# A change to a kernel

A Trainium2 kernel in raw Bass. Each change is traced through the code before it is run; then its result is given, and at the end why.

## The inputs

The reference program's inputs, by name, type and shape:

~~~text
x: float32 [16, 256, 32, 32]
L0_conv_Wp: float32 [768, 256]
L0_conv_bp: float32 [768]
L0_conv_Wo: float32 [256, 256]
L0_conv_bo: float32 [256]
L1_conv_norm_w: float32 [256]
L1_conv_norm_b: float32 [256]
L1_conv_qkv_w: float32 [768, 256]
L1_conv_proj_w: float32 [256, 256]
L1_conv_proj_b: float32 [256]
~~~

## The kernel

This version passes the check below. Parts that the changes do not touch are left out, as marked.

~~~python
import numpy as np
import concourse.bass as bass
import concourse.mybir as mybir
from contextlib import ExitStack
F32 = mybir.dt.float32
F32R = mybir.dt.float32r
ALU = mybir.AluOpType
ACT = mybir.ActivationFunctionType
AX = mybir.AxisListType
P = 128
B, C, HW = 16, 256, 32 * 32
HEADS, D = 4, 64
CC = C // P
JT = HW // P
HALF = 512
IT = HALF // P
# ... lines 17 to 21 left out
LEAD = 6
LAG = 2
PRO, BODY, LAST = "prologue", "body", "last"
LOOPS = B - 1
def heads(*hs):
    return [("H", h, c) for h in hs for c in range(2)]
L1_UNITS = [("L", 0, 1), ("L", 0, 0)]
REST_UNITS = [("H", 2, 1)] + heads(3)
NEXT_TILES = [(REST_UNITS[i // IT], i % IT) for i in range(LEAD)]
def tiles_of(units, gen):
    return [(u, it, gen) for u in units for it in range(IT)]
# ... lines 33 to 44 stand in the diff
        {10: ["O1a"], 13: ["O1b"], 16: ["s0", "s1"], 17: ["m0", "m1", "h0", "h1"]}),
}
def make_slots(kind):
    first_units = heads(0, 1) + [("H", 2, 0)]
    units = {PRO: first_units, BODY: REST_UNITS + first_units + L1_UNITS, LAST: REST_UNITS + L1_UNITS}[kind]
    lead_in, gap, fill, stat, do = SCHEDULE[kind]
# ... lines 51 to 55 left out
    slots = []
# ... lines 57 to 59 left out
        slots.append(dict(tile=t, score=ahead, fill=fill.get(s), stat=stat.get(s),
                          do=do.get(s, [])))
    return slots
SLOTS = {k: make_slots(k) for k in (PRO, BODY, LAST)}
# ... lines 64 to 68 left out
def finished(slots, s):
    return [slots[k]["tile"][0] for k in value_slots(slots, s) if slots[k]["tile"][1] == IT - 1]
def ring_order(kind):
    out = []
    for sl in SLOTS[kind]:
        out += [sl["fill"]] if sl["fill"] else []
        out += [sl["score"]] if sl["score"] else []
    return out
def softmax_tile(kind, s):
# ... lines 78 to 91 stand in the diff
    u, it, _ = slots[k]["tile"]
    return [(u, 2 * it), (u, 2 * it + 1)]
def order_of(pick):
    return {k: pick(k) for k in (PRO, BODY, LAST)}
def done_fills(kind, skip=()):
    return [sl["fill"] for sl in SLOTS[kind] if sl["fill"] and sl["fill"] not in skip]
def tasks(kind, names):
    return [d for sl in SLOTS[kind] for d in sl["do"] if d in names]
NEXT_X = ("y0", "y1")
NO_HI = ("W0", "W1")
ORDER = {
    "ring_full": order_of(ring_order),
    "t_full": order_of(lambda k: per_slot(k, lambda sl, s: jts(sl, s) if sl[s]["tile"] else [])),
# ... lines 105 to 112 stand in the diff
    "acc_done": order_of(lambda k: per_slot(k, finished)),
    "split_hi": order_of(lambda k: tasks(k, ("x0", "x1", "y0", "y1", "VS", "O0", "O1a", "O1b", "h0", "h1"))),
    "split_lo": order_of(lambda k: tasks(k, ("x0", "x1", "y0", "y1", "O0", "O1a", "O1b", "h0", "h1"))),
    "v3_lo": order_of(lambda k: tasks(k, ("VS",))),
    "h_done": order_of(lambda k: tasks(k, ("m0", "m1"))),
    "stats_done": order_of(lambda k: tasks(k, ("s0", "s1"))),
    "stat_full": order_of(lambda k: [sl["stat"] for sl in SLOTS[k] if sl["stat"]]),
    "stat_taken": order_of(lambda k: [sl["stat"] for sl in SLOTS[k] if sl["stat"]]),
    "affine_done": order_of(lambda k: ["affine"] if k != PRO else []),
}
assert len(ORDER["ring_full"][BODY]) % 2 == 0
class At:
    def __init__(self, kind, n):
        self.kind, self.n = kind, n
    def base(self, name):
        o = ORDER[name]
        if self.kind == PRO:
            return 0
        if self.kind == BODY:
            return self.n * len(o[BODY]) + len(o[PRO])
        return LOOPS * len(o[BODY]) + len(o[PRO]) - len([k for k in o[BODY] if k in NEXT_X])
    def back(self, name, key):
        before = [BODY] if self.kind == LAST else [PRO, BODY]
# ... lines 136 to 138 left out
    def of(self, name, key, previous=False):
        if previous:
            return self.base(name) - self.back(name, key)
        order = ORDER[name][self.kind]
        if self.kind == BODY and isinstance(self.n, int):
            order = [k for k in order if k not in NEXT_X]
        return self.base(name) + order.index(key) + 1
    def of_tile(self, name, tile):
# ... lines 147 to 152 stand in the diff
def build_program(nc, x, Wp, bp, Wo, bo, norm_w, norm_b, qkv_w, proj_w, proj_b, out):
    x_t = x.rearrange("b (cc p) h w -> b cc p (h w)", p=P)
    out_t = out.rearrange("b (cc p) h w -> b cc p (h w)", p=P)
    ctx = ExitStack()
    with ctx:
        def sb(name, shape, dt=F32):
            return ctx.enter_context(nc.sbuf_tensor(name, shape, dt))
        def sem(name):
            return ctx.enter_context(nc.semaphore(name))
        x_stage = sb("x_stage", [P, HW])
        resid = sb("resid", [P, CC, HW])
        chan_hi = sb("chan_hi", [P, CC, HW], F32R)
        chan_lo = sb("chan_lo", [P, CC, HW], F32R)
        q_st = sb("q_st", [P, HEADS, HW], F32R)
# ... lines 167 to 169 left out
        probs = sb("probs", [P, 2 * IT, HW])
        pt_hi = sb("pt_hi", [P, 4, HALF], F32R)
        pt_lo = sb("pt_lo", [P, 4, HALF], F32R)
        o_f = sb("o_f", [P, CC, HW])
# ... lines 174 to 179 left out
        wo_hi = sb("wo_hi", [P, CC, C], F32R)
        wo_lo = sb("wo_lo", [P, CC, C], F32R)
        a_hi = sb("a_hi", [P, CC, C], F32R)
        a_lo = sb("a_lo", [P, CC, C], F32R)
        b_hi = sb("b_hi", [P, CC, C], F32R)
        b_lo = sb("b_lo", [P, CC, C], F32R)
        bias0 = sb("bias0", [P, 3, CC])
        vecs = sb("vecs", [P, 4, CC])
        ident = sb("ident", [P, P])
        gmean = sb("gmean", [P, P])
# ... lines 190 to 195 stand in the diff
        varp = sb("varp", [P, CC])
        mhalf = sb("mhalf", [P, CC])
        rstd = sb("rstd", [P, CC])
        ga = sb("ga", [P, CC])
        gam = sb("gam", [P, CC])
        gb = sb("gb", [P, CC])
        raw_wp = probs[:, 0:2, :].rearrange("p a (b c) -> p (a b) c", c=C)
        raw_wo = probs[:, 2, 0:2 * C].rearrange("p (a c) -> p a c", c=C)
# ... lines 204 to 216 stand in the diff
        stats_done, affine_done = S["stats_done"], S["affine_done"]
        thi_done, tlo_done = sem("thi_done"), sem("tlo_done")
        chain = sem("chain")
        x_loaded, resid_loaded = sem("x_loaded"), sem("resid_loaded")
        k_dup = [sem("k_dup0"), sem("k_dup1")]
        q_moved = [sem("q_moved0"), sem("q_moved1")]
        stored = sem("stored")
        wp_loaded, w_loaded, vec_loaded, const_made, bias_scaled = sem("wp_loaded"), sem("w_loaded"), sem("vec_loaded"), sem("const_made"), sem("bias_scaled")
        K_COPIES, Q_COPIES = 6, 3
        CHAIN = 3
# ... lines 227 to 232 stand in the diff
            return o_f[:, 1, :] if name in ("x1", "h0") else x_stage[:, :]
        def lower_q(pair):
            return x_stage[:, :] if pair == 1 else o_f[:, 0, :]
        def stage_tasks(sl, kind, n):
            return [d for d in sl["do"] if not (final_pass(kind, n) and d in NEXT_X)]
        def attention_part(name):
            half = "ab".find(name[2:]) if name[2:] else None
            return int(name[1]), slice(0, HW) if half is None else slice(half * HALF, (half + 1) * HALF)
        def image_passes(kind, n):
            return 0 if kind == PRO else n if kind == BODY else LOOPS
        def x_loads(kind, n, name):
            if name[0] == "x":
                return 16 * CC
            image = 1 if kind == PRO else n + 2
# ... lines 247 to 249 left out
        def sp_part(sp, kind, n):
            at = At(kind, n)
            def load_x(image, cc):
                sp.dma_start(x_stage[:, :], x_t[image, cc]).then_inc(x_loaded, 16)
            low, high = slice(0, D), slice(D, 2 * D)
            def copy(dst, src, done):
                sp.dma_start(dst, src).then_inc(done, 16)
            def duplicate_k(pair):
                sp.wait_ge(lo_done, at.of("lo_done", f"K{pair}"))
                even, odd, done = 2 * pair, 2 * pair + 1, projections(kind, n) * K_COPIES * 16
                for k in (k_hh, k_ll):
                    for half in (low, high):
                        copy(k[half, odd, :].bitcast(F32), k[high, even, :].bitcast(F32), k_dup[pair])
                sp.wait_ge(k_dup[pair], done - 2 * 16)
                for k in (k_hh, k_ll):
                    copy(k[high, even, :].bitcast(F32), k[low, even, :].bitcast(F32), k_dup[pair])
            def stack_q(pair):
                lower = lower_q(pair)
                sp.wait_ge(lo_done, at.of("lo_done", f"Q{pair}"))
                even, odd, done = 2 * pair, 2 * pair + 1, projections(kind, n) * Q_COPIES * 16
                copy(q_st[low, odd, :].bitcast(F32), q_st[high, even, :].bitcast(F32), q_moved[pair])
                copy(q_st[high, odd, :].bitcast(F32), lower[high, :], q_moved[pair])
                sp.wait_ge(q_moved[pair], done - 16)
                copy(q_st[high, even, :].bitcast(F32), lower[low, :], q_moved[pair])
            def load_residual(image):
                sp.wait_ge(stored, (image * 4 + 1) * 16)
                for cc in range(CC):
                    sp.dma_start(resid[:, cc, :], x_t[image, cc]).then_inc(resid_loaded, 16)
            if kind == PRO:
                sp.sem_inc(stored, 16)
                wp_v = Wp.rearrange("(pr hh t d) c -> hh d t pr c", pr=2, hh=2, t=3)
                for hh in range(2):
                    for t in range(3):
                        sp.dma_start(raw_wp[D * hh:D * hh + D, 2 * t:2 * t + 2, :], wp_v[hh, :, t]).then_inc(wp_loaded, 16)
                for cc in range(CC):
                    sp.dma_start((x_stage[:, :], o_f[:, 1, :])[cc], x_t[0, cc]).then_inc(x_loaded, 16)
                bp_v = bp.rearrange("(pr hh t d) -> hh d t pr", pr=2, hh=2, t=3)
                for hh in range(2):
                    for t in range(3):
                        sp.dma_start(bias0[D * hh:D * hh + D, t, :], bp_v[hh, :, t],
                                     allow_slow_non_contiguous=True).then_inc(vec_loaded, 16)
                for i, v in enumerate((bo, norm_w, norm_b, proj_b)):
                    sp.dma_start(vecs[:, i, :], v.rearrange("(a p) -> p a", p=P),
                                 allow_slow_non_contiguous=True).then_inc(vec_loaded, 16)
# ... lines 294 to 325 stand in the diff
            slots = SLOTS[kind]
            ring_keys = ORDER["ring_full"][kind]
            def products(dst, terms, start=True, stop=True):
                for i, (lhs, rhs) in enumerate(terms):
                    last = nc.tensor.matmul(dst, lhs, rhs, start=start and i == 0,
                                            stop=stop and i == len(terms) - 1)
                return last
            def take_ring(key):
                i = ring_keys.index(key)
                if i >= 2:
                    old, previous = ring_keys[i - 2], False
                elif kind == PRO:
                    return ring[at.ring_buffer(key)]
                else:
                    old, previous = ORDER["ring_full"][BODY][i - 2], True
                if isinstance(old, str):
                    pe.wait_ge(lo_done, at.of("lo_done", old))
                elif previous and old[:2] == NEXT_TILES[-1]:
                    pe.wait_ge(exp_done, at.of("exp_done", (*old[:2], 0)))
                else:
                    pe.wait_ge(exp_done, at.of("exp_done", old, previous))
                return ring[at.ring_buffer(key)]
            def scores(tile):
# ... lines 349 to 351 left out
                if layer == "H":
                    if c == 0 and it == 0 and h % 2 == 0:
                        pe.wait_ge(lo_done, at.of("lo_done", f"K{h // 2}"))
                        pe.wait_ge(k_dup[h // 2], projections(kind, n) * K_COPIES * 16)
                        pe.wait_ge(q_moved[h // 2], projections(kind, n) * Q_COPIES * 16)
# ... lines 357 to 360 left out
                else:
                    if tile[0] == L1_UNITS[0] and it == 0:
                        pe.wait_ge(lo_done, at.of("lo_done", "g1"))
# ... lines 364 to 368 left out
                last.then_inc(ring_full, 1)
            def by_channel(dst, w_hi, w_lo, a_h, a_l):
                for j in range(2):
                    cols = slice(j * HALF, (j + 1) * HALF)
# ... lines 373 to 383 left out
            def filler(name):
# ... lines 385 to 404 left out
                elif name == "w5":
                    pe.wait_ge(lo_done, at.of("lo_done", "w3"))
# ... lines 407 to 409 left out
                elif name[0] in "QK":
                    t, pair = "QK".index(name[0]), int(name[1])
                    if kind == PRO:
                        pe.wait_ge(lo_done, at.of("lo_done", "w1"))
                        pe.wait_ge(split_hi, at.of("split_hi", "x1"))
                        pe.wait_ge(split_lo, at.of("split_lo", "x1"))
                    elif name == "K0":
                        pe.wait_ge(split_hi, at.base("split_hi"))
                        pe.wait_ge(split_lo, at.base("split_lo"))
                    cols = slice(pair * P, (pair + 1) * P)
# ... lines 420 to 424 left out
                elif name[0] == "W":
                    pe.wait_ge(split_hi, at.of("split_hi", "O1b"))
                    pe.wait_ge(split_lo, at.of("split_lo", "O1b"))
                    cols = slice(int(name[1]) * P, (int(name[1]) + 1) * P)
                    last = by_channel(dst, [wo_hi[:, cc, cols] for cc in range(CC)],
                                      [wo_lo[:, cc, cols] for cc in range(CC)], og_hi, og_lo)
                elif name[0] == "g":
                    pe.wait_ge(split_hi, at.of("split_hi", "h1"))
                    pe.wait_ge(split_lo, at.of("split_lo", "h1"))
                    cols = slice(int(name[1]) * P, (int(name[1]) + 1) * P)
                    last = by_channel(dst, [a_hi[:, cc, cols] for cc in range(CC)],
                                      [a_lo[:, cc, cols] for cc in range(CC)], chan_hi, chan_lo)
                else:
                    last = by_token(dst, "ab".index(name[1]), [b_hi[:, cc, :] for cc in range(CC)],
# ... lines 439 to 444 stand in the diff
                    moving = csum[:, :]
                else:
                    if kind == BODY:
                        pe.wait_ge(acc_done, at.of("acc_done", ("H", 0, 0)))
                    pe.wait_ge(stats_done, at.of("stats_done", "s1"))
                    moving = spread[:, :]
                products(acc[1 if name == "G1" else 0][:, 0:CC], [(gmean[:, :], moving)]).then_inc(stat_full, 1)
# ... lines 452 to 458 stand in the diff
                        pe.wait_ge(tlo_done, at.base("t_full") + i - 1)
                    for q in range(IT):
                        last = nc.tensor.transpose(tbank[jt % 2][:, q * P:(q + 1) * P],
                                                   probs[:, buf(u, q), jt * P:(jt + 1) * P], ident[:, :])
                    last.then_inc(t_full, 1)
            def values(s):
                order = ORDER["acc_done"][kind]
                for u, jt in jts(slots, s):
                    i = ORDER["t_full"][kind].index((u, jt))
                    first, final = jt == 0, jt == JT - 1
                    if first:
                        k = order.index(u)
                        if u[0] == "L":
                            pe.wait_ge(acc_done, at.base("acc_done") + k)
                        elif kind != PRO and k < 2:
                            pe.wait_ge(acc_done, at.base("acc_done"))
                        elif k >= 2:
# ... lines 476 to 483 stand in the diff
                            pe.wait_ge(v3_lo, at.base("v3_lo"))
                        if u == L1_UNITS[0]:
                            pe.wait_ge(lo_done, at.of("lo_done", "vb"))
                    pe.wait_ge(thi_done, at.base("t_full") + i + 1)
                    hi, lo = pt_hi[:, jt % 4, :], pt_lo[:, jt % 4, :]
                    if u[0] == "H":
                        v = v_st[:, u[1], jt, :]
                        nc.tensor.matmul(acc[u[2]][:, :], v, hi, start=first, stop=False)
                        pe.wait_ge(tlo_done, at.base("t_full") + i + 1)
                        last = nc.tensor.matmul(acc[u[2]][:, :], v, lo, start=False, stop=final)
                    else:
# ... lines 495 to 498 left out
                        pe.wait_ge(tlo_done, at.base("t_full") + i + 1)
# ... lines 500 to 520 left out
        def act_part(act, kind, n):
            at = At(kind, n)
            slots = SLOTS[kind]
            def upper(dst, src, **kw):
                return nc.scalar.activation(dst, src, ACT.Identity, **kw)
            def exponent(tile):
                u, it, _ = tile
                act.wait_ge(max_done, at.of("max_done", tile))
                free_probs(act, at, tile)
                b = buf(u, it)
                nc.scalar.activation(probs[:, b, :], ring[ring_of(at, tile)][:, :], ACT.Exp, bias=negmax[:, b:b + 1],
                                     accum_out=den[:, b:b + 1]).then_inc(exp_done, 1)
            def fill_hi(name):
                src = ring[at.ring_buffer(name)]
                act.wait_ge(ring_full, at.of("ring_full", name))
# ... lines 536 to 547 left out
                elif name[0] in "QK":
                    t, pair = "QK".index(name[0]), int(name[1])
                    dst = (q_st, k_hh)[t]
                    if kind == PRO:
                        if name == "K0":
                            act.wait_ge(vec_loaded, 10 * 16)
# ... lines 554 to 557 left out
                    else:
                        if pair == 0:
                            act.wait_ge(ring_full, at.base("ring_full") - ring_back(at, (("H", 1, 1), IT - 1, 0)))
                        else:
                            act.wait_ge(ring_full, at.of("ring_full", (("H", 3, 1), IT - 1, 0)))
# ... lines 563 to 565 left out
                elif name[0] == "V":
                    half = "ab".index(name[1])
                    if kind != PRO:
                        act.wait_ge(pv_done, at.of("pv_done", (("H", 2, 1), JT - 1)))
# ... lines 570 to 574 left out
                    if name == "Va":
                        act.wait_ge(split_lo, at.of("split_lo", "x1") if kind == PRO else at.base("split_lo"))
# ... lines 577 to 584 left out
            def task(name):
                if name[0] in "xy":
                    cc = int(name[1])
                    if name == "y0":
                        act.wait_ge(ring_full, at.of("ring_full", "K1" if kind == PRO else
                                                     (L1_UNITS[1], IT - 1, 0)))
                    act.wait_ge(x_loaded, x_loads(kind, n, name))
                    upper(chan_hi[:, cc, :], stage_of(name)).then_inc(split_hi, 1)
                elif name == "VS":
                    if kind == BODY:
                        act.wait_ge(pv_done, at.of("pv_done", (("H", 3, 1), JT - 1)))
                    act.wait_ge(hi_done, at.of("hi_done", "Vb"))
                    upper(v_st[:, HEADS - 1, :, 0:D],
# ... lines 598 to 608 stand in the diff
                    m = int(name[1])
                    act.wait_ge(stat_taken, at.of("stat_taken", "G1"))
                    if m == 1:
                        act.wait_ge(stats_done, at.of("stats_done", "s0"))
                    nc.scalar.activation(o_f[:, 1, :], resid[:, m, :], ACT.Square, bias=ngm[:, m:m + 1],
                                         accum_out=spread[:, m:m + 1]).then_inc(stats_done, 1)
                elif name in ("h0", "h1"):
                    cc = int(name[1])
                    act.wait_ge(h_done, at.of("h_done", f"m{cc}"))
                    if kind == BODY and cc == 0:
                        act.wait_ge(ring_full, at.of("ring_full", "K1"))
                    upper(chan_hi[:, cc, :], stage_of(name)).then_inc(split_hi, 1)
            def take_lower(u):
# ... lines 622 to 625 left out
                if h == 0 and c == 0:
                    act.wait_ge(q_moved[0], projections(kind, n) * Q_COPIES * 16)
                if h == 2 and c == 0 and kind == BODY:
                    act.wait_ge(split_lo, at.of("split_lo", "h1"))
                nc.scalar.activation(o_f[D * (h % 2):D * (h % 2) + D, h // 2, c * HALF:(c + 1) * HALF],
                                     acc[c][D:2 * D, :], ACT.Identity).then_inc(acc_lower, 1)
            for s, sl in enumerate(slots):
# ... lines 633 to 636 left out
                if sl["tile"]:
                    for u, jt in jts(slots, s):
                        i = ORDER["t_full"][kind].index((u, jt))
                        act.wait_ge(t_full, at.base("t_full") + i + 1)
                        if i >= 4 or kind != PRO:
                            act.wait_ge(pv_done, at.base("t_full") + i + 1 - 4)
# ... lines 643 to 652 left out
        def dve_part(dve, kind, n):
            at = At(kind, n)
            slots = SLOTS[kind]
# ... lines 656 to 661 left out
            def fill_lo(name):
                src = ring[at.ring_buffer(name)]
                if name in NO_HI:
                    dve.wait_ge(ring_full, at.of("ring_full", name))
# ... lines 666 to 672 left out
                elif name == "w2":
                    last = lower(wo_lo[:, :, :], src[:, 0:2 * C].rearrange("p (t c) -> p t c", t=2), wo_hi[:, :, :])
                elif name == "w3":
                    last = nc.vector.memset(mhalf[:, :], -0.5)
                elif name == "w4":
                    last = lower(a_lo[:, :, :], src[:, 0:2 * C].rearrange("p (t c) -> p t c", t=2), a_hi[:, :, :],
                                 scale=L1_SCALE)
                elif name == "w5":
                    last = lower(b_lo[:, :, :], src[:, 0:2 * C].rearrange("p (t c) -> p t c", t=2), b_hi[:, :, :])
                elif name[0] == "Q":
# ... lines 683 to 690 stand in the diff
                    if kind == PRO and pair == 0:
                        dve.wait_ge(vec_loaded, 10 * 16)
                    last = lower(k_ll[:, 2 * pair, :], src[:, :], k_hh[:, 2 * pair, :], bias=bias0[:, 1, pair:pair + 1])
                elif name[0] == "V":
                    half = "ab".index(name[1])
                    jt = slice(half * JT // 2, (half + 1) * JT // 2)
                    view = src[:, :].rearrange("p (j h d) -> p j h d", h=HEADS, d=D)
                    for h in range(HEADS - 1):
                        last = lower(v_st[:, h, jt, D:2 * D], view[:, :, h, :], v_st[:, h, jt, 0:D])
                elif name[0] == "W":
                    m = int(name[1])
                    dve.wait_ge(resid_loaded, (image_passes(kind, n) + 1) * CC * 16)
                    last = nc.vector.scalar_tensor_tensor(resid[:, m, :], src[:, :], vecs[:, 0, m:m + 1],
                                                          resid[:, m, :], ALU.add, ALU.add,
                                                          accum_out=csum[:, m:m + 1])
                elif name[0] == "g":
                    last = lower(og_lo[:, int(name[1]), :], src[:, :], og_hi[:, int(name[1]), :])
                else:
                    half = "ab".index(name[1])
                    jt = slice(half * JT // 2, (half + 1) * JT // 2)
# ... lines 711 to 719 stand in the diff
            def task(name):
                if name == "VS":
                    dve.wait_ge(split_hi, at.of("split_hi", "VS"))
                    stage = x_stage[:, 0:JT * D].rearrange("p (j d) -> p j d", d=D)
                    lower(v_st[:, HEADS - 1, :, D:2 * D], stage, v_st[:, HEADS - 1, :, 0:D]).then_inc(v3_lo, 1)
                elif name in ("m0", "m1"):
                    cc = int(name[1])
                    if cc == 1:
                        if kind == BODY:
                            dve.wait_ge(q_moved[1], projections(kind, n) * Q_COPIES * 16)
                    else:
                        dve.wait_ge(affine_done, at.of("affine_done", "affine"))
                    nc.vector.tensor_scalar(stage_of(f"h{cc}"), resid[:, cc, :], ga[:, cc:cc + 1], gb[:, cc:cc + 1],
                                            ALU.mult, ALU.add).then_inc(h_done, 1)
            def take_result(u):
# ... lines 735 to 748 stand in the diff
            for s, sl in enumerate(slots):
                tile = softmax_tile(kind, s)
                if tile:
                    b = buf(*tile[:2])
# ... lines 753 to 763 stand in the diff
                for u in done if urgent else []:
                    take_result(u)
                if sl["stat"]:
                    take_stat(sl["stat"])
                if sl["tile"]:
                    for u, jt in jts(slots, s):
                        i = ORDER["t_full"][kind].index((u, jt))
                        dve.wait_ge(thi_done, at.base("t_full") + i + 1)
                        lower(pt_lo[:, jt % 4, :], tbank[jt % 2][:, :], pt_hi[:, jt % 4, :]).then_inc(tlo_done, 1)
                for u in [] if urgent else done:
                    take_result(u)
                if sl["fill"]:
# ... lines 776 to 781 stand in the diff
            if kind == PRO:
                pool.memset(ident[:, :], 0.0).then_inc(const_made, 1)
                pool.memset(gmean[:, :], 1.0 / (GSIZE * HW)).then_inc(const_made, 1)
                pool.wait_ge(const_made, 2)
                pool.affine_select(out=ident[:, :], in_=ident[:, :], compare_op=ALU.not_equal, fill=1.0, base=0,
                                   pattern=[[-1, P]], channel_multiplier=1).then_inc(const_made, 1)
                g = gmean[:, :].rearrange("p (g c) -> p g c", c=GSIZE)
                pool.affine_select(out=g, in_=g, compare_op=ALU.is_ge, fill=0.0, base=0,
                                   pattern=[[-GSIZE, P // GSIZE], [0, GSIZE]], channel_multiplier=1).then_inc(const_made, 1)
# ... lines 791 to 806 stand in the diff
                        pool.tensor_tensor(dst[:, :], a[:, :], b[:, :], op).then_inc(
                            chain if i < CHAIN else affine_done, 1)
                for name in stage_tasks(sl, kind, n):
                    if name[0] in "xyOh":
                        if name[0] == "O":
                            cc, cols = attention_part(name)
                            hi, lo, src = og_hi, og_lo, o_f[:, cc, cols]
# ... lines 814 to 820 stand in the diff
            before = [BODY] if at.kind == LAST else [PRO, BODY]
            found = {len(ORDER["ring_full"][k]) - ORDER["ring_full"][k].index(key) - 1
                     for k in before if key in ORDER["ring_full"][k]}
            return min(found)
        def ring_value(at, tile):
            if tile in ORDER["ring_full"][at.kind]:
                return at.of("ring_full", tile)
            return at.of("ring_full", (tile[0], tile[1], 1), previous=True)
        def ring_of(at, tile):
            if tile in ORDER["ring_full"][at.kind]:
                return at.ring_buffer(tile)
            first = 0 if at.kind == PRO else len(ORDER["ring_full"][PRO])
            return (first - 1 - at.back("ring_full", (tile[0], tile[1], 1))) % 2
        def free_probs(act, at, tile):
            done = ORDER["t_full"][at.kind]
            u, it, gen = tile
# ... lines 837 to 845 left out
            elif at.kind != PRO:
                act.wait_ge(t_full, at.base("t_full") + (k + 1) * JT)
# ... lines 848 to 889 left out
~~~

## The check

Each version is built for the chip and then run in the instruction-level simulator with its race detector on. The run must end, and the outputs must be finite and agree with the reference within bounds. A version can fail by a data race, a semaphore race, a deadlock, NaN or inf, wrong values, a read of memory that it has not written, or a refusal by the build. The simulator fills memory that was never written with NaN and refuses most reads of bytes that still belong to an earlier tile.

## Change 1, to the kernel above

~~~diff
--- before.py
+++ after.py
@@ -33,12 +33,12 @@
 SCHEDULE = {
     PRO: (9 + LEAD, None,
         {0: "w0", 1: "w1", 2: "w2", 3: "K0", 4: "Q0", 5: "w3", 6: "w4", 7: "w5", 8: "Va", 9: "Vb", 14: "Q1", 16: "K1"},
-        {},
+        {10: "bo"},
         {0: ["x0", "x1"], 13: ["VS"], 20: ["y0"], 24: ["y1"], 33: ["O0"]}),
     BODY: (0, None,
         {0: "K0", 1: "Q0", 7: "Va", 9: "Vb", 15: "W0", 16: "W1", 18: "Q1", 19: "K1", 22: "g0", 23: "g1", 26: "va", 30: "vb"},
         {17: "G1", 19: "G2"},
-        {9: ["O1a"], 13: ["O1b"], 15: ["VS"], 17: ["s0"], 18: ["s1"], 19: ["m0", "h0"], 20: ["m1", "h1"], 34: ["y0"], 37: ["y1"], 38: ["O0"]}),
+        {10: ["O1a"], 14: ["O1b"], 15: ["VS"], 17: ["s0"], 18: ["s1"], 19: ["m0", "h0"], 20: ["m1", "h1"], 34: ["y0"], 37: ["y1"], 38: ["O0"]}),
     LAST: (0, (12, 14),
         {14: "W0", 15: "W1", 18: "g0", 19: "g1", 20: "va", 22: "vb"},
         {16: "G1", 17: "G2"},
@@ -78,14 +78,10 @@
     if s == 0:
         return None if kind == PRO else (*NEXT_TILES[-1], 0)
     return SLOTS[kind][s - 1]["score"]
-def norm_tile(kind, s):
-    if s == 0:
-        return None if kind == PRO else (*NEXT_TILES[-2], 0)
-    return softmax_tile(kind, s - 1)
 def softmax_order(kind):
     return [t for t in (softmax_tile(kind, s) for s in range(len(SLOTS[kind]))) if t]
-def norm_order(kind):
-    return [t for t in (norm_tile(kind, s) for s in range(len(SLOTS[kind]))) if t]
+def rden_units(kind):
+    return [(t[0], t[2]) for t in softmax_order(kind) if t[1] == IT - 1]
 def per_slot(kind, of):
     return [x for s in range(len(SLOTS[kind])) for x in of(SLOTS[kind], s)]
 def jts(slots, k):
@@ -105,8 +101,11 @@
     "pv_done": order_of(lambda k: per_slot(k, lambda sl, s: [j for v in value_slots(sl, s) for j in jts(sl, v)])),
     "max_done": order_of(softmax_order),
     "exp_done": order_of(softmax_order),
-    "rden_done": order_of(norm_order),
-    "norm_done": order_of(norm_order),
+    "rden_unit": order_of(lambda k: rden_units(k)),
+    "row_back0": order_of(lambda k: [r for r in rden_units(k) if r[0][2] == 0]),
+    "row_back1": order_of(lambda k: [r for r in rden_units(k) if r[0][2] == 1]),
+    "o_scaled": order_of(lambda k: [u for u in per_slot(k, finished) if u[0] == "H"]),
+    "part_done": order_of(lambda k: [(u, m) for u in per_slot(k, finished) if u[0] == "L" for m in range(CC)]),
     "hi_done": order_of(lambda k: done_fills(k, NO_HI)),
     "lo_done": order_of(done_fills),
     "acc_lower": order_of(lambda k: [u for u in per_slot(k, finished) if u[0] == "H"]),
@@ -147,6 +146,10 @@
         if tile in ORDER[name][self.kind]:
             return self.of(name, tile)
         return self.of(name, (tile[0], tile[1], 1), previous=True)
+    def of_unit(self, name, u):
+        if (u, 0) in ORDER[name][self.kind]:
+            return self.of(name, (u, 0))
+        return self.of(name, (u, 1), previous=True)
     def ring_buffer(self, key):
         first = 0 if self.kind == PRO else len(ORDER["ring_full"][PRO])
         return (first + ORDER["ring_full"][self.kind].index(key)) % 2
@@ -190,6 +193,7 @@
         negmax = sb("negmax", [P, 2 * IT])
         den = sb("den", [P, 2 * IT])
         rden = sb("rden", [P, 2 * IT])
+        rden_row = sb("rden_row", [P, HALF])
         csum = sb("csum", [P, CC])
         ngm = sb("ngm", [P, CC])
         spread = sb("spread", [P, CC])
@@ -204,13 +208,15 @@
         raw_pj = probs[:, 2, 2 * C:4 * C].rearrange("p (a c) -> p a c", c=C)
         raw_l1 = probs[:, 3:5, :].rearrange("p a (b c) -> p (a b) c", c=C)
         pj_t = probs[:, 5, 0:2 * C].rearrange("p (a c) -> p a c", c=C)
+        rows = nc.dram_tensor("rden_rows", [2, HALF], F32, kind="Internal").ap()
         ring = [ctx.enter_context(nc.psum_tensor(f"ring{i}", [P, HW], F32)) for i in range(2)]
         tbank = [ctx.enter_context(nc.psum_tensor(f"tbank{i}", [P, HALF], F32)) for i in range(2)]
         acc = [ctx.enter_context(nc.psum_tensor(f"acc{i}", [P, HALF], F32)) for i in range(2)]
         S = {name: sem(name) for name in ORDER}
         ring_full, t_full, pv_done = S["ring_full"], S["t_full"], S["pv_done"]
-        max_done, exp_done, rden_done = S["max_done"], S["exp_done"], S["rden_done"]
-        norm_done = S["norm_done"]
+        max_done, exp_done, rden_unit = S["max_done"], S["exp_done"], S["rden_unit"]
+        row_back, row_sent = (S["row_back0"], S["row_back1"]), sem("row_sent")
+        o_scaled, part_done = S["o_scaled"], S["part_done"]
         hi_done, lo_done, acc_lower, acc_done = S["hi_done"], S["lo_done"], S["acc_lower"], S["acc_done"]
         split_hi, split_lo, v3_lo, h_done = S["split_hi"], S["split_lo"], S["v3_lo"], S["h_done"]
         stat_full, stat_taken = S["stat_full"], S["stat_taken"]
@@ -227,6 +233,14 @@
         block = ctx.enter_context(nc.Block())
         def buf(unit, it):
             return unit[2] * IT + it
+        def row_of(kind, u):
+            if u[2] == 1:
+                return rden_row[:, :]
+            if u in (("H", 3, 0), ("H", 0, 0)):
+                return resid[:, 0, 0:HALF] if kind == PRO else x_stage[:, HALF:HW]
+            return q_st[:, 1, 0:HALF].bitcast(F32)
+        def row_rows(u):
+            return slice(0, P) if u[0] == "L" else slice(D * (u[1] % 2), D * (u[1] % 2) + D)
         def final_pass(kind, n):
             return kind == BODY and isinstance(n, int)
         def stage_of(name):
@@ -294,32 +308,73 @@
                 sp.dma_start(raw_wo, Wo.rearrange("(a p) c -> p a c", p=P)).then_inc(w_loaded, 16)
                 sp.dma_start(raw_pj, proj_w.rearrange("(a p) c -> p a c", p=P)).then_inc(w_loaded, 16)
                 sp.dma_start(raw_l1[:, 0:6, :], qkv_w.rearrange("(a p) c -> p a c", p=P)).then_inc(w_loaded, 16)
-            if kind == LAST:
-                load_residual(B - 1)
-            else:
+            def spread_row(u, gen=0, reuse=None):
+                sp.wait_ge(rden_unit, at.of("rden_unit", (u, gen)))
+                row, cols = rows[u[2]].rearrange("(t p) -> p t", p=P), u[2] * IT
+                sp.dma_start(row[:, 0:2], rden[:, cols:cols + 2], allow_slow_non_contiguous=True).then_inc(row_sent, 16)
+                if reuse:
+                    sp.wait_ge(S[reuse[0]], at.of(*reuse))
+                sp.dma_start(row[:, 2:4], rden[:, cols + 2:cols + 4], allow_slow_non_contiguous=True).then_inc(row_sent, 16)
+                sp.wait_ge(row_sent, 32 * at.of("rden_unit", (u, gen)))
+                part = row_rows(u)
+                sp.dma_start(row_of(kind, u)[part, :], rows[u[2]:u[2] + 1].to_broadcast([part.stop - part.start, HALF])
+                             ).then_inc(row_back[u[2]], 16)
+            def store(u):
+                sp.wait_ge(acc_done, at.of("acc_done", u))
+                cols = slice(u[2] * HALF, u[2] * HALF + HALF)
+                image = n if kind == BODY else B - 1
+                for cc in range(CC):
+                    sp.dma_start(out_t[image, cc, :, cols], resid[:, cc, cols]).then_inc(stored, 16)
+            another = kind != LAST and not final_pass(kind, n)
+            image = 1 if kind == PRO else n + 2
+            H21, H30, H31, H00, H01, H10, H11, H20 = REST_UNITS + heads(0, 1) + [("H", 2, 0)]
+            if kind == PRO:
                 duplicate_k(0)
                 stack_q(0)
-                if kind == BODY:
-                    load_residual(n)
+                spread_row(H00)
                 stack_q(1)
                 duplicate_k(1)
-            if kind != LAST and not final_pass(kind, n):
-                image = 1 if kind == PRO else n + 2
-                if kind == PRO:
-                    sp.wait_ge(q_moved[1], Q_COPIES * 16)
-                else:
-                    sp.wait_ge(split_lo, at.of("split_lo", "h1"))
-                load_x(image, 0)
+                if another:
+                    load_x(image, 0)
+                spread_row(H01)
+                spread_row(H10, reuse=("ring_full", (H11, IT - 1, 0)))
                 sp.wait_ge(split_lo, at.of("split_lo", "y0"))
                 load_x(image, 1)
-            if kind != PRO:
-                image = n if kind == BODY else B - 1
-                for u in L1_UNITS:
-                    sp.wait_ge(acc_done, at.of("acc_done", u))
-                    cols = slice(u[2] * HALF, u[2] * HALF + HALF)
-                    for cc in range(CC):
-                        sp.dma_start(out_t[image, cc, :, cols], resid[:, cc, cols]).then_inc(stored, 16)
-            if kind == LAST:
+                spread_row(H11, reuse=("o_scaled", H01))
+                spread_row(H20, reuse=("o_scaled", H10))
+                spread_row(H21, 1, reuse=("o_scaled", H11))
+            elif kind == BODY:
+                duplicate_k(0)
+                stack_q(0)
+                spread_row(H30)
+                load_residual(n)
+                spread_row(H31, reuse=("o_scaled", H21))
+                spread_row(H00, reuse=("o_scaled", H30))
+                spread_row(H01, reuse=("o_scaled", H31))
+                stack_q(1)
+                duplicate_k(1)
+                spread_row(H10, reuse=("ring_full", (H11, IT - 1, 0)))
+                if another:
+                    sp.wait_ge(split_lo, at.of("split_lo", "h1"))
+                    load_x(image, 0)
+                spread_row(H11, reuse=("o_scaled", H01))
+                spread_row(H20, reuse=("o_scaled", H10))
+                spread_row(L1_UNITS[0], reuse=("o_scaled", H11))
+                if another:
+                    sp.wait_ge(split_lo, at.of("split_lo", "y0"))
+                    load_x(image, 1)
+                spread_row(L1_UNITS[1], reuse=("o_scaled", H20))
+                store(L1_UNITS[0])
+                spread_row(H21, 1)
+                store(L1_UNITS[1])
+            else:
+                spread_row(H30)
+                load_residual(B - 1)
+                spread_row(H31, reuse=("o_scaled", H21))
+                spread_row(L1_UNITS[0], reuse=("o_scaled", H31))
+                spread_row(L1_UNITS[1])
+                store(L1_UNITS[0])
+                store(L1_UNITS[1])
                 sp.wait_ge(stored, (B * 4 + 1) * 16)
         def pe_part(pe, kind, n):
             at = At(kind, n)
@@ -439,6 +494,15 @@
                                     [b_lo[:, cc, :] for cc in range(CC)])
                 last.then_inc(ring_full, 1)
             def stat(name):
+                if name == "bo":
+                    pe.wait_ge(vec_loaded, 10 * 16)
+                    pe.wait_ge(lo_done, at.of("lo_done", "w2"))
+                    for m in range(CC):
+                        last = products(acc[1][:, m:m + 1], [
+                            (w[:, cc, m * P:(m + 1) * P].bitcast(F32), bias0[:, 2, cc:cc + 1])
+                            for cc in range(CC) for w in (wo_hi, wo_lo)])
+                    last.then_inc(stat_full, 1)
+                    return
                 if name == "G1":
                     pe.wait_ge(lo_done, at.of("lo_done", "W1"))
                     pe.wait_ge(acc_done, at.of("acc_done", ("H", 3, 1)))
@@ -452,7 +516,7 @@
             def transposes(s):
                 u, it, _ = slots[s]["tile"]
                 if it == 0:
-                    pe.wait_ge(norm_done, at.of_tile("norm_done", (u, IT - 1, 0)))
+                    pe.wait_ge(exp_done, at.of_tile("exp_done", (u, IT - 1, 0)))
                 for u, jt in jts(slots, s):
                     i = ORDER["t_full"][kind].index((u, jt))
                     if i >= 2 or kind != PRO:
@@ -476,8 +540,8 @@
                             pe.wait_ge(acc_done, at.base("acc_done") + k - 1)
                         if u == ("H", 0, 0):
                             pe.wait_ge(lo_done, at.of("lo_done", "Vb"))
-                        if u == ("H", 0, 1) and kind == BODY:
-                            pe.wait_ge(stat_taken, at.of("stat_taken", "G1"))
+                        if u == ("H", 0, 1):
+                            pe.wait_ge(stat_taken, at.of("stat_taken", "G1" if kind == BODY else "bo"))
                         if u == ("H", 1, 0) and kind == BODY or u == L1_UNITS[0] and kind == LAST:
                             pe.wait_ge(stat_taken, at.of("stat_taken", "G2"))
                         if u == ("H", 3, 0):
@@ -598,11 +662,11 @@
                           x_stage[:, 0:JT * D].rearrange("p (j d) -> p j d", d=D)).then_inc(split_hi, 1)
                 elif name[0] == "O":
                     if name == "O0":
-                        act.wait_ge(acc_done, at.of("acc_done", ("H", 1, 1)))
+                        act.wait_ge(o_scaled, at.of("o_scaled", ("H", 1, 1)))
                         if kind == BODY:
                             act.wait_ge(ring_full, at.of("ring_full", (L1_UNITS[1], IT - 1, 0)))
                     else:
-                        act.wait_ge(acc_done, at.of("acc_done", ("H", 3, "ab".index(name[2]))))
+                        act.wait_ge(o_scaled, at.of("o_scaled", ("H", 3, "ab".index(name[2]))))
                     pair, cols = attention_part(name)
                     upper(og_hi[:, pair, cols], o_f[:, pair, cols]).then_inc(split_hi, 1)
                 elif name in ("s0", "s1"):
@@ -683,8 +747,11 @@
                     pair = int(name[1])
                     if pair == 1:
                         dve.wait_ge(v3_lo, at.of("v3_lo", "VS"))
+                        if kind == BODY:
+                            dve.wait_ge(o_scaled, at.of("o_scaled", ("H", 0, 0)))
                     elif kind == BODY:
                         dve.wait_ge(split_lo, at.base("split_lo"))
+                        dve.wait_ge(o_scaled, at.base("o_scaled"))
                     last = lower(lower_q(pair), src[:, :], q_st[:, 2 * pair, :], bias=bias0[:, 0, pair:pair + 1])
                 elif name[0] == "K":
                     pair = int(name[1])
@@ -711,9 +778,11 @@
                     last = lower(v1_lo[:, jt, :], src[:, :].rearrange("p (j c) -> p j c", c=C), v1_hi[:, jt, :])
                 last.then_inc(lo_done, 1)
             def take_stat(name):
-                src = acc[1 if name == "G1" else 0]
+                src = acc[0 if name == "G2" else 1]
                 dve.wait_ge(stat_full, at.of("stat_full", name))
-                if name == "G1":
+                if name == "bo":
+                    nc.vector.tensor_tensor(vecs[:, 0, :], src[:, 0:CC], vecs[:, 0, :], ALU.add).then_inc(stat_taken, 1)
+                elif name == "G1":
                     nc.vector.tensor_scalar(ngm[:, :], src[:, 0:CC], -1.0, None, ALU.mult).then_inc(stat_taken, 1)
                 else:
                     nc.vector.tensor_scalar(varp[:, :], src[:, 0:CC], EPS, None, ALU.add).then_inc(stat_taken, 1)
@@ -735,14 +804,18 @@
                 layer, h, c = u
                 cols = slice(c * HALF, (c + 1) * HALF)
                 if layer == "H":
+                    dve.wait_ge(row_back[c], 16 * at.of_unit(f"row_back{c}", u))
                     dve.wait_ge(acc_lower, at.of("acc_lower", u))
                     rows = slice(D * (h % 2), D * (h % 2) + D)
                     o = o_f[rows, h // 2, cols]
-                    nc.vector.scalar_tensor_tensor(o, acc[c][0:D, :], bias0[rows, 2, h // 2:h // 2 + 1], o,
-                                                   ALU.add, ALU.add).then_inc(acc_done, 1)
+                    nc.vector.tensor_tensor(o, acc[c][0:D, :], o, ALU.add).then_inc(acc_done, 1)
                 else:
+                    dve.wait_ge(row_back[c], 16 * at.of_unit(f"row_back{c}", u))
                     dve.wait_ge(pv_done, at.of("pv_done", (u, JT - 1)))
                     for m in range(CC):
+                        nc.vector.tensor_tensor(acc[m][:, :], acc[m][:, :], row_of(kind, u), ALU.mult).then_inc(part_done, 1)
+                    for m in range(CC):
+                        dve.wait_ge(part_done, at.of("part_done", (u, m)))
                         last = nc.vector.scalar_tensor_tensor(resid[:, m, cols], acc[m][:, :], vecs[:, 3, m:m + 1],
                                                               resid[:, m, cols], ALU.add, ALU.add)
                     last.then_inc(acc_done, 1)
@@ -753,11 +826,6 @@
                     dve.wait_ge(ring_full, ring_value(at, tile))
                     nc.vector.tensor_reduce(negmax[:, b:b + 1], ring[ring_of(at, tile)][:, :], axis=AX.X, op=ALU.max,
                                             negate=True).then_inc(max_done, 1)
-                tile = norm_tile(kind, s)
-                if tile:
-                    b = buf(*tile[:2])
-                    dve.wait_ge(exp_done, at.of_tile("exp_done", tile))
-                    nc.vector.reciprocal(rden[:, b:b + 1], den[:, b:b + 1]).then_inc(rden_done, 1)
                 done = finished(slots, s)
                 urgent = s + 1 < len(slots) and any(
                     slots[v]["tile"][0][0] == "L" for v in value_slots(slots, s + 1)) or ("H", 3, 1) in done
@@ -776,6 +844,11 @@
                     fill_lo(sl["fill"])
                 for name in stage_tasks(sl, kind, n):
                     task(name)
+                tile = softmax_tile(kind, s)
+                if tile and tile[1] == IT - 1:
+                    cols = slice(buf(tile[0], 0), buf(tile[0], 0) + IT)
+                    dve.wait_ge(exp_done, at.of("exp_done", tile))
+                    nc.vector.reciprocal(rden[:, cols], den[:, cols]).then_inc(rden_unit, 1)
         def pool_part(pool, kind, n):
             at = At(kind, n)
             slots = SLOTS[kind]
@@ -791,16 +864,27 @@
                 pool.wait_ge(const_made, 4)
                 pool.affine_select(out=g, in_=g, compare_op=ALU.is_ge, fill=0.0, base=GSIZE - 1,
                                    pattern=[[GSIZE, P // GSIZE], [0, GSIZE]], channel_multiplier=-1).then_inc(const_made, 1)
+            behind = (split_lo, at.base("split_lo")) if kind != PRO else None
+            halves = False
             for s, sl in enumerate(slots):
-                tile = norm_tile(kind, s)
-                if tile:
-                    b = buf(*tile[:2])
-                    pool.wait_ge(rden_done, at.of("rden_done", tile))
-                    pool.tensor_tensor(probs[:, b, :], probs[:, b, :], rden[:, b:b + 1].to_broadcast([P, HW]), ALU.mult).then_inc(norm_done, 1)
+                for u in finished(slots, s):
+                    if u[0] == "H":
+                        part = row_rows(u)
+                        o = o_f[part, u[1] // 2, u[2] * HALF:(u[2] + 1) * HALF]
+                        if behind:
+                            pool.wait_ge(*behind)
+                        if kind != PRO and s < 6:
+                            pool.wait_ge(o_scaled, at.base("o_scaled"))
+                        pool.wait_ge(acc_done, at.of("acc_done", u))
+                        pool.tensor_tensor(o, o, row_of(kind, u)[part, :], ALU.mult).then_inc(o_scaled, 1)
+                        behind, halves = (o_scaled, at.of("o_scaled", u)), True
                 if sl["stat"] == "G2":
                     steps = [(rstd, varp, mhalf, ALU.pow), (ga, rstd, vecs[:, 1, :], ALU.mult),
                              (gam, ngm, ga, ALU.mult), (gb, vecs[:, 2, :], gam, ALU.add)]
+                    if halves:
+                        pool.wait_ge(*behind)
                     pool.wait_ge(stat_taken, at.of("stat_taken", "G2"))
+                    behind, halves = (affine_done, at.of("affine_done", "affine")), False
                     for i, (dst, a, b, op) in enumerate(steps):
                         if i:
                             pool.wait_ge(chain, image_passes(kind, n) * CHAIN + i)
@@ -814,7 +898,10 @@
                         else:
                             cc, cols = int(name[1]), slice(0, HW)
                             hi, lo, src = chan_hi, chan_lo, stage_of(name)
+                        if halves:
+                            pool.wait_ge(*behind)
                         pool.wait_ge(split_hi, at.of("split_hi", name))
+                        behind, halves = (split_lo, at.of("split_lo", name)), False
                         pool.tensor_tensor(lo[:, cc, cols], src, hi[:, cc, cols].bitcast(F32),
                                            ALU.subtract).then_inc(split_lo, 1)
         def ring_back(at, key):
~~~

### Trace

1. The hunks, in order.
- SCHEDULE: PRO gains stat "bo" at slot 10; BODY moves O1a/O1b to slots 10/14.
- `norm_tile`/`norm_order` go; `rden_units` arrives, one entry per unit.
- ORDER: `rden_done`/`norm_done` give way to `rden_unit`, `row_back0/1`, `o_scaled`, `part_done`. `of_unit` is added.
- Memory: SBUF `rden_row` (2 KiB per partition) and DRAM `rows` [2, 512]. `row_of` borrows `resid`, `x_stage` upper half, or `q_st[:, 1]`.
- SP: `spread_row` and `store` are added and all of SP's order is rewritten.
- PE: stat "bo" in `acc[1]`; transposes wait on `exp_done`.
- ACT: O tasks wait on `o_scaled`.
- DVE: Q lo fills wait on `o_scaled`; `take_stat`, `take_result` and the reciprocal change.
- Pool: scales `o_f` per unit, with `behind` waits.

2. Stat "bo". PE waits `vec_loaded` 160 (6 + 4 loads) and `lo_done` of "w2", then writes columns 0 and 1 of `acc[1]`. Would the second group's start flag spoil column 0? The start clears bits, not data, and column 0 is complete by then, as the Trainium skill's PSUM page describes. The first unit to accumulate in `acc[1]` is H01, which now waits on `stat_taken` "bo" in PRO. The fold is algebraically right: normalised weights sum to one, so the V bias contributes Wo·bv, added to `vecs[:, 0]`. DVE's `stat_full` wait also follows the vector loads. Closed.

3. Index of the spread row. `rows[c].rearrange("(t p) -> p t")` puts `rden[p, 4c+t]` at t*128+p, which is the query column of the accumulator. The broadcast goes to 64 partitions for H and 128 for L. `row_sent` must reach 32 per unit before the read-back, so the DRAM write is complete before it is read. That read-after-write is ordered.

4. Can `rden` or `rows[c]` be overwritten while still read? In BODY, unit k has its last tile at slot 4k+3, scored six slots earlier and softmaxed at 4k-2. With LAG 2 its result is taken about 4k+5 (the exact `value_slots` lines are left out). The preceding unit of the same c is k-2, taken at 4k-3, where DVE waits `row_back`. The reciprocal at the end of slot 4k-2 follows. H00 (k=3): H30 is taken at 9, the reciprocal comes at 10. L01 (k=8): H11 at 29, reciprocal at 30. H21 for the next pass: L01 at 37, reciprocal at 38. `rden_unit` therefore also orders the next DRAM write after the old read-back.

5. `of_unit` for H21. BODY holds (H21, 1) last in `row_back1`, after H31, H01, H11, L01; PRO has H01, H11, then (H21, 1). In both it is the last entry, so the value from `previous=True` is the same from either predecessor. The counts agree.

6. Borrowed `q_st[:, 1]`. H10 overwrites it after `ring_full` of (H11, 3), the last score of head 1. H20 waits `o_scaled` of H10, L00 in BODY waits that of H20. Who protects the next `stack_q(0)`? It waits `lo_done` Q0, and DVE's BODY Q0 has `dve.wait_ge(o_scaled, at.base("o_scaled"))`; `store(L1_UNITS[1])` waits `acc_done` for L00. Both uses are covered.

7. Borrowed `x_stage[:, 512:]` in BODY. H30 lands after `duplicate_k(0)` waited for K0, and K0 on PE waited `split_lo` base, which includes y1. VS uses columns 0 to 511 only. H00 waits `o_scaled` of H30. Q1's low part writes the whole buffer at slot 18 after `o_scaled` of H00, whose result was taken at slot 17. No overlap.

8. Borrowed `resid[:, 0, 0:512]` for H00 in PRO. BODY 0's `load_residual` finds `stored` at 16 already, so that wait gives nothing. But SP has earlier waited for `o_scaled` of H11 (H21's reuse), which is later in Pool's count than H00. Closed by `spread_row(H21, 1, reuse=("o_scaled", H11))`.

9. The removed block in SP. The old text had, for PRO, `sp.wait_ge(q_moved[1], Q_COPIES * 16)` before `load_x(image, 0)`. The new PRO order is `stack_q(1)`, `duplicate_k(1)`, then `if another: load_x(image, 0)` with no wait. Does something else take its place?
- `stack_q(1)` has `lower = x_stage`. It issues copy 1 (from `q_st`), copy 2 (reads `x_stage[64:128]`), waits `q_moved[1]` ≥ 48 - 16 = 32 (on a projection count of one), then issues copy 3: `copy(q_st[high, even, :].bitcast(F32), lower[low, :], q_moved[pair])`, reading `x_stage[0:64]`. Nothing in the function waits for 48.
- `duplicate_k(1)` waits `lo_done` of K1, a DVE fill. DVE's K branch waits in PRO only for pair 0's vectors; its printed lines never wait on `q_moved[1]`.
- It then waits `k_dup[1]` ≥ 96 - 32 = 64: four K copies on another semaphore, not the Q copy.
- `load_x(1, 0)` then writes all 128 partitions of `x_stage`.

10. Could the queue order copy 3 before that load? Both issue from SP. The Trainium skill's DMA page says completion is not FIFO per issuing engine and that nothing orders DMAs across the 16 engines; the ordering available is the completion semaphore. A 64-partition copy and a 128-partition load place the same rows on engines by their own shapes. K copies finishing says nothing of copy 3. PE's head 2 scores do wait `q_moved[1]` 48, but SP waits on nothing of theirs before the load. So copy 3's read of `x_stage[0:64]` and the load's write have no edge between them: a write-after-read race, in PRO, on every run.

11. BODY's twin: `load_x` still waits `split_lo` h1; h1 follows m1, and m1 has `dve.wait_ge(q_moved[1], ...)`. Ordered there, so the fault is confined to PRO.

12. Remaining places. `part_done` orders the in-place PSUM multiply before the add on DVE. Pool's operands share start partitions and lie in SBUF, legal for it. PRO waits at H00 before Q1: H00's last tile is softmaxed about slot 13, ahead of Q1 at 14, so no cycle shows.

13. Weighing. The arithmetic, counts and borrowed buffers hold on the printed lines; the lost `q_moved[1]` wait does not. The missing edge is the same on every schedule, and the race detector should name `x_stage`, written by the image 1 load while the last Q1 copy may still read it. The forecast is a data race in the prologue.

Verdict before the run: it fails with a data race (chance of passing: 8 in 100).

### Result

The version passed the check. It also gave the right result on a Trainium2 chip.

## Why change 1 passed

A near version failed with a data race:

~~~text
RaceCondition: Serialization hazard (Pool instruction with Q7 core 4 reading SBUF partitions 64-79 then Pool instruction with Q7 core 0 reading SBUF partitions 64-79): the earlier instruction is Pool instruction #16 and engine Pool is only synchronized with Pool instructions through #14 when the current instruction issues; two Q7 cores both reading, or both writing, the same 16 SBUF partitions at the same time can corrupt data and hang the Pool engine (seen on trn2 hardware). Make the Pool engine wait for the earlier instruction's completion before it issues the current one.
Earlier instruction:
[cut]
~~~

From that version to this one (the hunks that bear on the fault; 2 others are left out):

~~~diff
--- before.py
+++ after.py
@@ -864,4 +865,6 @@
                 pool.affine_select(out=g, in_=g, compare_op=ALU.is_ge, fill=0.0, base=GSIZE - 1,
                                    pattern=[[GSIZE, P // GSIZE], [0, GSIZE]], channel_multiplier=-1).then_inc(const_made, 1)
+            behind = (split_lo, at.base("split_lo")) if kind != PRO else None
+            halves = False
             for s, sl in enumerate(slots):
                 for u in finished(slots, s):
@@ -869,10 +872,18 @@
                         part = row_rows(u)
                         o = o_f[part, u[1] // 2, u[2] * HALF:(u[2] + 1) * HALF]
+                        if behind:
+                            pool.wait_ge(*behind)
+                        if kind != PRO and s < 6:
+                            pool.wait_ge(o_scaled, at.base("o_scaled"))
                         pool.wait_ge(acc_done, at.of("acc_done", u))
                         pool.tensor_tensor(o, o, row_of(kind, u)[part, :], ALU.mult).then_inc(o_scaled, 1)
+                        behind, halves = (o_scaled, at.of("o_scaled", u)), True
                 if sl["stat"] == "G2":
                     steps = [(rstd, varp, mhalf, ALU.pow), (ga, rstd, vecs[:, 1, :], ALU.mult),
                              (gam, ngm, ga, ALU.mult), (gb, vecs[:, 2, :], gam, ALU.add)]
+                    if halves:
+                        pool.wait_ge(*behind)
                     pool.wait_ge(stat_taken, at.of("stat_taken", "G2"))
+                    behind, halves = (affine_done, at.of("affine_done", "affine")), False
                     for i, (dst, a, b, op) in enumerate(steps):
                         if i:
~~~

The easiest place to break is Pool's new half-height multiply. `row_rows` starts odd heads at partition 64, while the `split_lo` subtractions start at 0 and cover 128 partitions. Counting Q7 cores from the operand's start, core 4 of a subtraction and core 0 of an odd head's multiply both take partitions 64-79, exactly the pair in the near version's message. That message supplies the rule: Pool must wait for the earlier instruction's completion before issuing the later one. Program order is not enough.

The message names no source lines. Likely, in the prologue, it is the y1 subtraction followed by H10's multiply. Now `behind, halves = (split_lo, at.of("split_lo", name)), False` records the subtraction, and `if behind: pool.wait_ge(*behind)` waits for it before the multiply. The opposite order is held by `if halves`.

The prologue's dropped `q_moved[1]` wait is also harmless, by the DMA page. Copy 3 and the four K copies issued after it each span 64 partitions, so k is 16 for all. Each engine's increment lands only after its earlier writes. SP's `sp.wait_ge(k_dup[pair], done - 2 * 16)`, 64 in PRO if projections is one there, thus implies that copy 3 has finished before `load_x(image, 0)`. That the race detector uses this argument is likely, not shown.

The trace in hindsight. Step 10 went wrong: "K copies finishing says nothing of copy 3." It took the page's "not FIFO per issuing engine" without its condition, a later DMA that uses fewer engines than the earlier one. Its comparison of the 64-partition copy with the 128-partition load was beside the point; the first four K copies in between have copy 3's shape, are issued after it and are waited for in full. Strongly ordered increments on the same 16 engines then close the read. Step 9's own statements are true, but step 11's "the fault is confined to PRO" and step 13 inherit the error, so the claimed race "on every run" is absent from the passing version.

Step 12 closed Pool with "operands share start partitions and lie in SBUF", which concerns one instruction's operands. No step compared successive Pool instructions with starts 0 and 64, or tested the `behind` waits, listed in step 1, with their `halves` flag. The printed `row_rows` and the waits showed where to look.

To carry over. When a change adds Pool instructions starting at partition 64 beside ones starting at 0, check that each waits for the other's completion. When it drops a DMA wait, check whether a full-count wait on a later DMA of the same queue covers the same SDMA engines before calling a race.
